# A change to a kernel

A Trainium2 kernel in Tile for eight cores. Each change is traced through the code before it is run; then its result is given, and at the end why.

## The inputs

From the reference program:

~~~python
kernel_name = 'mk_sandwich_d1_jaxref_r4_60825c'
~~~

The reference program's inputs, by name, type and shape, before any split over the cores:

~~~text
L0_attn_hidden_states: bfloat16 [4, 1024, 512]
L0_attn_Wq: bfloat16 [2048, 512]
L0_attn_bq: bfloat16 [2048]
L0_attn_Wk: bfloat16 [512, 512]
L0_attn_bk: bfloat16 [512]
L0_attn_Wv: bfloat16 [512, 512]
L0_attn_bv: bfloat16 [512]
L0_attn_Wo: bfloat16 [512, 2048]
L0_ffn_gate_w: bfloat16 [32, 512]
L0_ffn_bias_corr: bfloat16 [32]
L0_ffn_up_w: bfloat16 [32, 256, 512]
L0_ffn_down_w: bfloat16 [32, 512, 256]
L0_ffn_shared_up_w: bfloat16 [1024, 512]
L0_ffn_shared_down_w: bfloat16 [512, 1024]
~~~

## The kernel

This version passes the check below.

~~~python
import contextlib
import numpy as np
import concourse.bass as bass
import concourse.tile as tile
from concourse import mybir
from concourse.libnrt import PhysicalAddress, get_dma_mask_from_physical, logical_to_physical_core_id
F = mybir.dt.float32
B = mybir.dt.bfloat16
U32 = mybir.dt.uint32
A = mybir.AluOpType
AF = mybir.ActivationFunctionType
X = mybir.AxisListType.X
PSUM = bass.MemoryType.PSUM
POOL = mybir.EngineType.Pool
GROUPS = [list(range(8))]
PAD = -(2.0 ** 99)
HIT = -(2.0 ** 100)
def input_shard_spec():
    c8 = ("core_a", "core_b", "hbm")
    return {
        "L0_attn_hidden_states": (("core_a", "core_b"), "hbm", None),
        "L0_attn_Wq": (c8, None),
        "L0_attn_Wo": (None, c8),
        "L0_ffn_up_w": (c8, None, None),
        "L0_ffn_down_w": (c8, None, None),
        "L0_ffn_shared_up_w": (c8, None),
        "L0_ffn_shared_down_w": (None, c8),
    }
def _phys(arm, rank):
    return logical_to_physical_core_id(arm.logical - arm.logical % 8 + rank)
def _mask(arm, src, dst):
    return get_dma_mask_from_physical(_phys(arm, src), _phys(arm, dst))
def _send(cc, arm, dst_rank, out_ap, in_ap, sem):
    pa = PhysicalAddress.from_phys(_phys(arm, dst_rank))
    cc.remote_dma(out_ap, in_ap, remote_sem=sem, pid=pa.pnc, routing_id=pa.rid,
                  dma_engine_mask=_mask(arm, arm.logical % 8, dst_rank))
def _constants():
    p = np.arange(128)
    e, rt = p // 32, p % 32
    c = {}
    c["ident"] = np.eye(128)
    c["tri"] = (p[:, None] <= p[None, :])
    same = e[:, None] == e[None, :]
    c["pre"] = same & (rt[:, None] < rt[None, :])
    c["inc"] = same & (rt[:, None] <= rt[None, :])
    c["iota"] = np.tile(np.arange(256)[None, :], (128, 1))
    c["row"] = np.stack([512 * (rt // 4) + 256 * (rt % 4 // 2), rt % 2], 1)
    cb = np.concatenate([np.asarray(v, np.float32) for v in c.values()], 1)
    cols, off = {}, 0
    for k, v in c.items():
        cols[k] = (off, v.shape[1])
        off += v.shape[1]
    f = {}
    f["slot"] = p[:, None] + 128 * np.arange(2)[None, :]
    f["trash"] = 3840.0 + p[:, None] + 128 * (np.arange(8)[None, :] % 2)
    cf = np.concatenate([np.asarray(v, np.float32) for v in f.values()], 1)
    off = 0
    for k, v in f.items():
        cols[k] = (off, v.shape[1])
        off += v.shape[1]
    return cb, cf, cols
def kernel(tc, ins, outs):
    import ml_dtypes
    nc = tc.nc
    V = nc.vector
    i = {k[3:]: v[tuple(slice(None) for _ in v.shape)] for k, v in ins.items()}
    out = outs[0][:, :, :]
    xin = i["attn_hidden_states"]
    cb_, cf_, ccol = _constants()
    ctb = nc.inline_tensor(cb_.astype(ml_dtypes.bfloat16), name="ctb")
    ctf = nc.inline_tensor(cf_, name="ctf")
    xg = nc.dram_tensor("xg", [4096, 512], B)
    dense = nc.dram_tensor("dense", [4096 + 256, 512], B)
    with contextlib.ExitStack() as st:
        sb = st.enter_context(tc.tile_pool(name="sb", bufs=1))
        wk = st.enter_context(tc.tile_pool(name="wk", bufs=2))
        ps = st.enter_context(tc.tile_pool(name="ps", bufs=1, space=PSUM))
        def trp():
            return ps.tile([128, 8, 128], B, name="tr", tag="mm", bufs=4)
        def mmp(shape):
            return ps.tile(shape, F, name="mm", tag="mm", bufs=4)
        def pair(which):
            return ps.tile([128, 2, 512], F, name="pr" + which, tag="pr" + which)
        def after(dma, ins):
            tc.add_manual_dep(dma.ins, ins.ins.name,
                              mybir.DependencyInfo(mybir.DependencyClass.Sync, mybir.DependencyReason.DATA),
                              reason="the send takes the DMA engines first")
        def transpose8(blocks, dst, eng):
            tp = trp()
            for n, b_ in enumerate(blocks):
                nc.tensor.transpose(tp[:, n, :], b_, ident)
            n = len(blocks)
            if eng == "a":
                nc.scalar.copy(dst, tp[:, 0:n, :])
            else:
                V.tensor_copy(dst, tp[:, 0:n, :])
        nc.scalar.preload_act_table_set("natural_log_exp_and_others")
        x = sb.tile([128, 4, 512], B, name="x")
        cst = sb.tile([128, cb_.shape[1]], B, name="cst")
        csf = sb.tile([128, cf_.shape[1]], F, name="csf")
        early = sb.tile([128, 16384], B, name="early", tag="FIN")
        def part_of(o, cnt, pat=None, **kw):
            ap = early[:, o:o + cnt]
            return ap.rearrange(pat, **kw) if pat else ap
        xnT = part_of(0, 2048, "p (a f) -> p a f", a=4)
        wkvn = part_of(2048, 4096, "p (n a f) -> p n a f", n=2, a=4)
        wkv = part_of(6144, 4096, "p (n a f) -> p n a f", n=2, a=4)
        wqs = part_of(10240, 1024)
        won = part_of(11264, 1024, "p (a f) -> p a f", a=4)
        sun = part_of(12288, 512)
        sdn = part_of(12800, 512, "p (a f) -> p a f", a=4)
        wqn = part_of(13312, 1024, "p (a f) -> p a f", a=2)
        xT = part_of(14336, 2048, "p (t a f) -> p t a f", t=4, a=4)
        eun = sb.tile([128, 4, 2, 512], B, name="eun", tag="HS")
        edn = sb.tile([128, 4, 4, 256], B, name="edn", tag="YE")
        ld = nc.sync.dma_start
        la = nc.scalar.dma_start
        for t in range(4):
            ld(out=x[:, t, :], in_=xin[0, t * 128:(t + 1) * 128, :])
        la(out=cst[:], in_=ctb[:])
        la(out=wqn, in_=i["attn_Wq"].rearrange("(h p) c -> p h c", p=128))
        gwn = sb.tile([32, 512], B, name="gwn")
        la(out=gwn[:], in_=i["ffn_gate_w"])
        ld(out=wkvn[:, 0], in_=i["attn_Wk"].rearrange("(j p) c -> p j c", p=128))
        ld(out=wkvn[:, 1], in_=i["attn_Wv"].rearrange("(j p) c -> p j c", p=128))
        brow = sb.tile([2, 1024], B, name="brow")
        nc.gpsimd.memset(brow[:, 0:512], 1.0)
        bqn = sb.tile([16, 128], B, name="bqn")
        gbr = sb.tile([1, 32], B, name="gbr")
        nc.gpsimd.dma_start(out=brow[0:1, 0:512], in_=i["attn_bk"].unsqueeze(0))
        nc.gpsimd.dma_start(out=brow[0:1, 512:1024], in_=i["attn_bv"].unsqueeze(0))
        ld(out=won, in_=i["attn_Wo"].rearrange("(o p) e -> p o e", p=128))
        ld(out=sun, in_=i["ffn_shared_up_w"])
        ld(out=sdn, in_=i["ffn_shared_down_w"].rearrange("(o p) e -> p o e", p=128))
        nc.gpsimd.dma_start(out=bqn[:], in_=i["attn_bq"].rearrange("(h d) -> h d", d=128))
        nc.gpsimd.dma_start(out=gbr[:], in_=i["ffn_bias_corr"].unsqueeze(0))
        nc.gpsimd.dma_start(out=csf[:], in_=ctf[:])
        zero = sb.tile([128, 544], B, name="zero")
        nc.gpsimd.memset(zero[:], 0.0)
        def C(name):
            o, n = ccol[name]
            return (csf if name in ("slot", "trash") else cst)[:, o:o + n]
        ident = C("ident")
        iota = C("iota")
        ones = sb.tile([128, 128], B, name="ones")
        V.memset(ones[:], 1.0)
        def const(v, name):
            t_ = sb.tile([128, 1], F, name=name)
            V.memset(t_[:], v)
            return t_
        eps5, eps6, neg1 = const(1e-5, "eps5"), const(1e-6, "eps6"), const(-1.0, "neg1")
        def ln_stats(src, name):
            s6 = wk.tile([128, 6], F, name=name + "6", tag="s6")
            V.bn_stats(s6[:], src)
            mv = wk.tile([128, 2], F, name=name + "mv", tag="mv")
            V.bn_aggr(mv[:], s6[:])
            rs = wk.tile([128, 1], F, name=name + "rs", tag="rs")
            nc.scalar.activation(rs[:], mv[:, 1:2], AF.Ln, bias=eps5[:])
            nc.scalar.activation(rs[:], rs[:], AF.Exp, scale=-0.5)
            return mv, rs
        xn = sb.tile([128, 4, 512], B, name="xn", tag="N")
        def ln1(t):
            mv, rs = ln_stats(x[:, t, :], f"l1{t}")
            V.tensor_scalar(xn[:, t, :], x[:, t, :], mv[:, 0:1], rs[:], A.subtract, A.mult)
            transpose8([xn[:, t, cc * 128:cc * 128 + 128] for cc in range(4)],
                       xnT[:, :, t * 128:t * 128 + 128], "a")
        big = sb.tile([128, 16384], B, name="big", tag="BIG")
        sqT = big[:, 0:8192].rearrange("p (h f) -> p h f", h=16)
        wqT = big[:, 8192:16384].rearrange("p (h c f) -> p h c f", h=16, c=4)
        for t in range(4):
            transpose8([x[:, t, cc * 128:cc * 128 + 128] for cc in range(4)], xT[:, t], "a")
        ln1(0)
        transpose8([wqn[:, h, cc * 128:cc * 128 + 128] for h in range(2) for cc in range(4)],
                   wqs.rearrange("p (h f) -> p h f", f=128), "v")
        wqd = big[:, 8192:16384].rearrange("p (r f) -> p r f", r=8)
        with tc.collective(replica_groups=GROUPS, shared_outs=[wqd], sems=1, stream="wq") as cc_:
            (s0,) = cc_.sems
            inc = cc_.remote_dma_broadcast_einops(wqd, wqs, remote_sem=s0, repeat="R p f -> S p R f")
            wq_sent = cc_.last_trigger
            cc_.wait_inc(s0, inc, acquire=[wqd])
        after(ld(out=eun[:], in_=i["ffn_up_w"].rearrange("e (h p) d -> p e h d", p=128)), wq_sent)
        after(ld(out=edn[:], in_=i["ffn_down_w"].rearrange("e (o p) h -> p e o h", p=128)), wq_sent)
        for t in range(1, 4):
            ln1(t)
        wkT, wvT = wkv[:, 0], wkv[:, 1]
        for n, wT in ((0, wkT), (1, wvT)):
            for a in range(2):
                transpose8([wkvn[:, n, j, cc * 128:cc * 128 + 128] for cc in (2 * a, 2 * a + 1) for j in range(4)],
                           wT[:, 2 * a:2 * a + 2, :], "av"[a])
        gwp = trp()
        for cc in range(4):
            nc.tensor.transpose(gwp[:, cc, 0:32], gwn[:, cc * 128:cc * 128 + 128], ident[0:32, 0:32])
        gwT = sb.tile([128, 4, 32], B, name="gwT")
        V.tensor_copy(gwT[:], gwp[:, 0:4, 0:32])
        bvp = mmp([128, 512])
        nc.tensor.matmul(bvp[:], lhsT=ones[0:1, :], rhs=brow[0:1, 512:1024], start=True, stop=True)
        bvb = sb.tile([128, 4, 128], F, name="bvb")
        nc.scalar.copy(bvb[:].rearrange("p g e -> p (g e)"), bvp[:])
        sk = sb.tile([128, 4, 512], B, name="sk", tag="S")
        vx = sb.tile([128, 4, 4, 129], B, name="vx", tag="T")
        nc.gpsimd.memset(vx[:, :, :, 128:129], 1.0)
        for t in range(4):
            kp = mmp([128, 512])
            for cc in range(4):
                nc.tensor.matmul(kp[:], lhsT=xnT[:, cc, t * 128:t * 128 + 128], rhs=wkT[:, cc, :], start=cc == 0, stop=False)
            nc.tensor.matmul(kp[:], lhsT=ones[0:2, :], rhs=brow[:, 0:512], start=False, stop=True)
            ek = wk.tile([128, 512], B, name="ek", tag="em")
            nc.scalar.activation(ek[:], kp[:], AF.Exp, bias=neg1[:])
            V.scalar_tensor_tensor(out=sk[:, t, :], in0=ek[:], scalar=1.0, in1=kp[:], op0=A.min, op1=A.max)
            vp = mmp([128, 512])
            for cc in range(4):
                nc.tensor.matmul(vp[:], lhsT=xnT[:, cc, t * 128:t * 128 + 128], rhs=wvT[:, cc, :], start=cc == 0, stop=cc == 3)
            V.tensor_tensor(vx[:, t, :, 0:128], vp[:].rearrange("p (g e) -> p g e", g=4), bvb[:], A.add)
        kvs = sb.tile([128, 516], B, name="kvs")
        for g2 in range(2):
            kvp = mmp([128, 2, 129])
            for gg in range(2):
                g = g2 * 2 + gg
                for t in range(4):
                    nc.tensor.matmul(kvp[:, gg, :], lhsT=sk[:, t, g * 128:g * 128 + 128], rhs=vx[:, t, g, :], start=t == 0, stop=t == 3)
            if g2:
                V.tensor_copy(kvs[:, g2 * 258:g2 * 258 + 258], kvp[:].rearrange("p g e -> p (g e)"))
            else:
                nc.scalar.copy(kvs[:, g2 * 258:g2 * 258 + 258], kvp[:].rearrange("p g e -> p (g e)"))
        kvr = sb.tile([128, 516], B, name="kvr")
        with tc.collective(replica_groups=GROUPS, shared_outs=[kvr[:]], sems=1, stream="kv") as cc_:
            (s0,) = cc_.sems
            for arm in tc.SwitchCoreId([POOL], n=128):
                r_ = arm.logical % 8
                _send(cc_, arm, r_ ^ 1, kvr[:], kvs[:], s0)
                cc_.wait_inc(s0, _mask(arm, r_ ^ 1, r_).bit_count(), acquire=[kvr[:]])
        wst = sb.tile([128, 8, 1152], B, name="wst", tag="WO")
        sst = sb.tile([128, 8, 1024], B, name="sst")
        wos = sb.tile([128, 1152], B, name="wos")
        sos = sb.tile([128, 1024], B, name="sos")
        transpose8([won[:, ob, h * 128:h * 128 + 128] for h in range(2) for ob in range(4)],
                   wos[:, 0:1024].rearrange("p (h f) -> p h f", f=128), "v")
        transpose8([sun[:, cc * 128:cc * 128 + 128] for cc in range(4)] + [sdn[:, ob, :] for ob in range(4)],
                   sos[:].rearrange("p (h f) -> p h f", f=128), "a")
        wgp = mmp([128, 2, 32])
        for h in range(2):
            for ob in range(4):
                nc.tensor.matmul(wgp[:, h, :], lhsT=won[:, ob, h * 128:h * 128 + 128], rhs=gwT[:, ob, :], start=ob == 0, stop=ob == 3)
        wgo = wos[:, 1024:1152].rearrange("p (h a f) -> p h a f", h=2, a=2)
        V.tensor_copy(wgo[:, :, 0, :], wgp[:])
        V.tensor_tensor(wgo[:, :, 1, :], wgp[:], wgo[:, :, 0, :], A.subtract)
        with tc.collective(replica_groups=GROUPS, shared_outs=[wst[:]], sems=1, stream="wo") as cc_:
            (s0,) = cc_.sems
            inc = cc_.remote_dma_broadcast_einops(wst[:], wos[:], remote_sem=s0, repeat="R p f -> S p R f")
            cc_.wait_inc(s0, inc, acquire=[wst[:]])
        with tc.collective(replica_groups=GROUPS, shared_outs=[sst[:]], sems=1, stream="sh") as cc_:
            (s0,) = cc_.sems
            inc = cc_.remote_dma_broadcast_einops(sst[:], sos[:], remote_sem=s0, repeat="R p f -> S p R f")
            wo_sent = cc_.last_trigger
            cc_.wait_inc(s0, inc, acquire=[sst[:]])
        dflat = dense[:, :].rearrange("(a b) c -> a (b c)", b=34).rearrange("a (n f) -> a n f", n=32)
        for n in range(4):
            after(ld(out=dflat[:, 8 * n:8 * n + 8, :], in_=zero[:].unsqueeze(1).broadcast_to([128, 8, 544])), wo_sent)
        def woT(h):
            return wst[:, h // 2, (h % 2) * 512:(h % 2) * 512 + 512]
        def wg(h):
            return wst[:, h // 2, 1024 + (h % 2) * 64:1024 + (h % 2) * 64 + 64]
        def suT(hb, cc):
            return sst[:, hb, cc * 128:cc * 128 + 128]
        def sdT(hb):
            return sst[:, hb, 512:1024]
        bqp = trp()
        nc.tensor.transpose(bqp[:, 0, 0:16], bqn[:], ident[0:16, 0:16])
        bq = sb.tile([128, 16], F, name="bq")
        bq1 = sb.tile([128, 16], F, name="bq1")
        V.tensor_copy(bq[:], bqp[:, 0, 0:16])
        V.tensor_scalar(bq1[:], bq[:], 1.0, None, A.add)
        kv = sb.tile([128, 4, 129], B, name="kv")
        ksb = sb.tile([128, 4, 128], B, name="ksb")
        def qhead(h):
            qp = mmp([128, 512])
            for cc in range(4):
                nc.tensor.matmul(qp[:], lhsT=wqT[:, h, cc, :], rhs=xnT[:, cc, :], start=cc == 0, stop=cc == 3)
            eq = wk.tile([128, 512], B, name="eq", tag="eq", bufs=3)
            nc.scalar.activation(eq[:], qp[:], AF.Exp, bias=bq[:, h:h + 1])
            em = wk.tile([128, 512], B, name="em", tag="em")
            V.tensor_scalar(em[:], eq[:], 1.0, None, A.min)
            V.scalar_tensor_tensor(out=sqT[:, h, :], in0=qp[:], scalar=bq1[:, h:h + 1], in1=em[:], op0=A.add, op1=A.max)
        rr = {}
        def norm(j):
            np_ = pair("n")
            for a in range(2):
                nc.tensor.matmul(np_[:, a, :], lhsT=ksb[:, j // 2, :], rhs=sqT[:, 2 * j + a, :], start=True, stop=True)
            r = rr[j] = wk.tile([128, 2, 512], F, name="r", tag="r")
            nc.scalar.activation(r[:], np_[:], AF.Ln, bias=eps6[:])
            nc.scalar.activation(r[:], r[:], AF.Exp, scale=-1.0)
        def attend(j):
            ap_ = pair("a")
            for a in range(2):
                nc.tensor.matmul(ap_[:, a, :], lhsT=kv[:, j // 2, 0:128], rhs=sqT[:, 2 * j + a, :], start=True, stop=True)
            V.tensor_tensor(sqT[:, 2 * j:2 * j + 2, :], ap_[:], rr[j][:], A.mult)
        AHEAD = 1
        for j in range(8 + AHEAD + 1):
            if j == AHEAD:
                V.tensor_tensor(kv[:].rearrange("p g e -> p (g e)"), kvs[:], kvr[:], A.add)
                V.tensor_copy(ksb[:], kv[:, :, 128:129].broadcast_to([128, 4, 128]))
            if j < 8:
                qhead(2 * j)
                qhead(2 * j + 1)
            if AHEAD <= j < 8 + AHEAD:
                norm(j - AHEAD)
            if j > AHEAD:
                attend(j - AHEAD - 1)
        gbp = mmp([128, 2, 32])
        nc.tensor.matmul(gbp[:, 0, :], lhsT=ones[0:1, :], rhs=gbr[:], start=True, stop=True)
        for cc in range(4):
            nc.tensor.matmul(gbp[:, 1, :], lhsT=ones[:], rhs=gwT[:, cc, :], start=cc == 0, stop=cc == 3)
        gbg = sb.tile([128, 2, 32], F, name="gbg")
        V.tensor_copy(gbg[:], gbp[:])
        gb, gsum = gbg[:, 0, :], gbg[:, 1, :]
        lxp = mmp([128, 4, 32])
        lx = sb.tile([128, 4, 32], F, name="lx")
        for t in range(4):
            for cc in range(4):
                nc.tensor.matmul(lxp[:, t, :], lhsT=xT[:, t, cc, :], rhs=gwT[:, cc, :], start=cc == 0, stop=cc == 3)
        V.tensor_copy(lx[:], lxp[:])
        x1 = sb.tile([128, 4, 512], F, name="x1")
        x1n = sb.tile([128, 4, 512], B, name="x1n", tag="S")
        x1T = sb.tile([128, 4, 512], B, name="x1T", tag="T")
        mall = sb.tile([128, 32, 4], B, name="mall")
        wall = sb.tile([128, 32, 4], B, name="wall")
        gsp = sb.tile([128, 4, 12], F, name="gsp")
        mkp = sb.tile([128, 4, 36], F, name="mkp")
        m8 = sb.tile([128, 2, 4, 8], F, name="m8")
        nc.gpsimd.memset(gsp[:], PAD)
        nc.gpsimd.memset(mkp[:], PAD)
        cs = sb.tile([128, 4], F, name="cs")
        xgp = xg[:, :].rearrange("(r h p b) c -> h r p (b c)", r=8, h=2, b=2)
        zps = {}
        def proj(t):
            zps[t] = pair("na"[t % 2])
            for h in range(16):
                at = sqT[:, h, t * 128:t * 128 + 128]
                nc.tensor.matmul(zps[t][:, 0, :], lhsT=at, rhs=woT(h), start=h == 0, stop=h == 15)
                last = nc.tensor.matmul(zps[t][:, 1, 0:64], lhsT=at, rhs=wg(h), start=h == 0, stop=h == 15)
            return last
        def norms(t):
            zp, lz = zps[t][:, 0, :], zps[t][:, 1, 0:64]
            u = x1[:, t, :]
            st_ = {}
            def stats(src, k):
                s6 = wk.tile([128, 6], F, name=f"s6{k}{t}", tag="s6")
                V.bn_stats(s6[:], src)
                yield
                mv = wk.tile([128, 2], F, name=f"mv{k}{t}", tag="mv" + k)
                V.bn_aggr(mv[:], s6[:])
                rs = wk.tile([128, 1], F, name=f"rs{k}{t}", tag="rs" + k)
                nc.scalar.activation(rs[:], mv[:, 1:2], AF.Ln, bias=eps5[:])
                nc.scalar.activation(rs[:], rs[:], AF.Exp, scale=-0.5)
                st_[k] = mv, rs
                yield
            yield from stats(zp, "a")
            mv, rs = st_["a"]
            V.scalar_tensor_tensor(out=u, in0=zp, scalar=rs[:], in1=x[:, t, :], op0=A.mult, op1=A.add)
            yield
            yield from stats(u, "b")
            mv2, rs2 = st_["b"]
            lg = wk.tile([128, 32], F, name="lg", tag="lg")
            V.scalar_tensor_tensor(out=lg[:], in0=lz[:, 0:32], scalar=rs[:], in1=lx[:, t, :], op0=A.mult, op1=A.add)
            yield
            V.scalar_tensor_tensor(out=lg[:], in0=lz[:, 32:64], scalar=rs[:], in1=lg[:], op0=A.mult, op1=A.add)
            yield
            V.scalar_tensor_tensor(out=lg[:], in0=gsum, scalar=mv2[:, 0:1], in1=lg[:], op0=A.mult, op1=A.subtract)
            nc.scalar.activation(exs[:, t, :], lg[:], AF.Exp, scale=rs2[:])
            yield
            nr = wk.tile([128, 1], F, name="nr", tag="nr")
            V.scalar_tensor_tensor(out=nr[:], in0=mv2[:, 0:1], scalar=-1.0, in1=rs2[:], op0=A.mult, op1=A.mult)
            nc.scalar.activation(x1n[:, t, :], u, AF.Identity, scale=rs2[:], bias=nr[:])
            yield
            V.tensor_tensor(cs[:, t:t + 1], mv[:, 0:1], rs[:], A.mult)
            yield
        def route(t):
            ex = exs[:, t, :]
            sc = wk.tile([128, 32], F, name="sc", tag="sc")
            V.tensor_scalar(ex, ex, 1.0, None, A.add)
            yield
            V.reciprocal(sc[:], ex)
            yield
            scc = wk.tile([128, 32], F, name="scc", tag="scc")
            V.tensor_tensor(scc[:], sc[:], gb, A.add)
            yield
            v4 = scc[:].rearrange("p (g k) -> p g k", k=4)
            mx = wk.tile([128, 8, 2], F, name="mx", tag="mx")
            sm = wk.tile([128, 8, 2], F, name="sm", tag="sm")
            V.tensor_tensor(mx[:], v4[:, :, 0:2], v4[:, :, 2:4], A.max)
            V.tensor_tensor(sm[:], v4[:, :, 0:2], v4[:, :, 2:4], A.add)
            yield
            ga = wk.tile([128, 8], F, name="ga", tag="ga")
            gm = wk.tile([128, 8], F, name="gm", tag="gm")
            V.tensor_tensor(ga[:], mx[:, :, 0], mx[:, :, 1], A.add)
            V.tensor_tensor(gm[:], sm[:, :, 0], sm[:, :, 1], A.max)
            yield
            V.tensor_tensor(gsp[:, t, 0:8], ga[:], gm[:], A.max)
            yield
            V.max(m8[:, 0, t, :], gsp[:, t, :])
            yield
            V.memset(m8[:, 0, t, 4:8], PAD)
            yield
            gr = wk.tile([128, 12], F, name="gr", tag="gr")
            V.match_replace(gr[:], m8[:, 0, t, :], gsp[:, t, :], HIT)
            yield
            V.scalar_tensor_tensor(out=mkp[:, t, 0:32].rearrange("p (g k) -> p g k", k=4),
                                   in0=gr[:, 0:8].unsqueeze(2).broadcast_to([128, 8, 4]), scalar=HIT,
                                   in1=v4, op0=A.is_equal, op1=A.mult)
            yield
            V.max(m8[:, 1, t, :], mkp[:, t, :])
            yield
            V.memset(m8[:, 1, t, 4:8], PAD)
            yield
            mr = wk.tile([128, 36], F, name="mr", tag="mr")
            V.match_replace(mr[:], m8[:, 1, t, :], mkp[:, t, :], HIT)
            yield
            w = wk.tile([128, 32], F, name="w", tag="w")
            ss = wk.tile([128, 2], F, name="ss", tag="ss")
            V.scalar_tensor_tensor(out=w[:], in0=mr[:, 0:32], scalar=HIT, in1=sc[:], op0=A.is_equal, op1=A.mult, accum_out=ss[:, 0:1])
            V.tensor_scalar(mall[:, :, t], mr[:, 0:32], HIT, None, A.is_equal)
            yield
            V.tensor_scalar(ss[:, 0:1], ss[:, 0:1], 1e-20, None, A.add)
            yield
            V.reciprocal(ss[:, 1:2], ss[:, 0:1])
            yield
            V.tensor_scalar(wall[:, :, t], w[:], ss[:, 1:2], 2.5, A.mult, A.mult)
            yield
        def together(*gens):
            gens = list(gens)
            while gens:
                for g in list(gens):
                    if next(g, gens) is gens:
                        gens.remove(g)
        def spread(a):
            with tc.collective(replica_groups=GROUPS, shared_outs=[xg[:, :]], sems=1, stream=f"xg{a}") as cc_:
                (s0,) = cc_.sems
                inc = cc_.remote_dma_broadcast_einops(xgp[a], x1n[:, 2 * a:2 * a + 2, :].rearrange("p t c -> p (t c)"), remote_sem=s0,
                                                      repeat="R p f -> S R p f", exact_deps=True)
                cc_.wait_inc(s0, inc, acquire=[xgp[a]])
        exs = sb.tile([128, 4, 32], F, name="exs")
        euT = sb.tile([128, 4, 2, 4, 128], B, name="euT")
        edT = sb.tile([128, 4, 2, 512], B, name="edT")
        xx = sb.tile([128, 8192], B, name="xx", tag="WO")
        xe = xx[:, 0:4096].rearrange("p (s f) -> p s f", s=8)
        xeT = xx[:, 4096:8192].rearrange("p (e c f) -> p e c f", e=4, c=4)
        hs = sb.tile([128, 8, 512], B, name="hs", tag="HS")
        def blocks(n):
            e = n // 2
            tp = trp()
            if n % 2 == 0:
                src = [eun[:, e, hb, cc * 128:cc * 128 + 128] for hb in range(2) for cc in range(4)]
                dst = euT[:, e, :, :, :].rearrange("p h c f -> p (h c) f")
            else:
                src = [edn[:, e, ob, hb * 128:hb * 128 + 128] for hb in range(2) for ob in range(4)]
                dst = edT[:, e, :, :].rearrange("p h (o f) -> p (h o) f", f=128)
            for k, b_ in enumerate(src):
                nc.tensor.transpose(tp[:, k, :], b_, ident)
            return lambda: nc.scalar.copy(dst, tp[:])
        def share_up(hb):
            up = mmp([128, 512])
            for cc in range(4):
                nc.tensor.matmul(up[:], lhsT=suT(hb, cc), rhs=x1T[:, cc, :], start=cc == 0, stop=cc == 3)
            rl = wk.tile([128, 512], B, name="rl2", tag="em")
            nc.scalar.activation(rl[:], up[:], AF.Relu)
            V.scalar_tensor_tensor(out=hs[:, hb, :], in0=up[:], scalar=0.0, in1=rl[:], op0=A.max, op1=A.mult)
        st.enter_context(tc.manual_schedule(engines={mybir.EngineType.PE, mybir.EngineType.Activation, mybir.EngineType.DVE}))
        proj(0)
        proj(1)
        together(norms(0))
        proj(2)
        together(norms(1), route(0))
        spread(0)
        proj(3)
        together(norms(2), route(1))
        cp_ = [blocks(n) for n in range(4)]
        n3, r2 = norms(3), route(2)
        for _ in range(3):
            next(n3)
            next(r2)
        cp_[0]()
        together(n3, r2)
        spread(1)
        cp_[1]()
        cp_.append(blocks(4))
        cp_[2]()
        cp_.append(blocks(5))
        cp_[3]()
        cp_.append(blocks(6))
        cp_[4]()
        cp_.append(blocks(7))
        cp_[5]()
        together(route(3))
        cwp = mmp([128, 2, 128])
        nc.tensor.matmul(cwp[:, 0, :], lhsT=mall[:].rearrange("p e t -> p (e t)"), rhs=C("tri"), start=True, stop=True)
        nc.tensor.matmul(cwp[:, 1, :], lhsT=wall[:].rearrange("p e t -> p (e t)"), rhs=ident, start=True, stop=True)
        cw = sb.tile([128, 2, 128], B, name="cw")
        V.tensor_copy(cw[:], cwp[:])
        win = sb.tile([128, 2, 128], B, name="win")
        with tc.collective(replica_groups=GROUPS, shared_outs=[win[:]], sems=1, stream="wt") as cc_:
            (s0,) = cc_.sems
            inc = cc_.remote_dma_broadcast_einops(win[:].rearrange("p a f -> p (a f)"), cw[:].rearrange("p a f -> p (a f)"), remote_sem=s0,
                                                  rearrange="R (S e t) f -> S (e R t) f", sizes=dict(e=4, t=4))
            cc_.wait_inc(s0, inc, acquire=[win[:]])
        cp_[6]()
        cp_[7]()
        for t in range(4):
            transpose8([x1n[:, t, cc * 128:cc * 128 + 128] for cc in range(4)], x1T[:, :, t * 128:t * 128 + 128], "a")
        cin, wsl = win[:, 0, :], win[:, 1, :]
        cpp = mmp([128, 2])
        nc.tensor.matmul(cpp[:, 0:1], lhsT=C("pre"), rhs=cin[:, 127:128], start=True, stop=True)
        nc.tensor.matmul(cpp[:, 1:2], lhsT=C("inc"), rhs=cin[:, 127:128], start=True, stop=True)
        cpi = sb.tile([128, 2], F, name="cpi")
        V.tensor_copy(cpi[:], cpp[:])
        oa = sb.tile([128, 256], B, name="oa")
        oh = sb.tile([128, 256], B, name="oh")
        cpb = sb.tile([128, 128], B, name="cpb")
        nc.scalar.activation(cpb[:], ones[:], AF.Copy, scale=cpi[:, 0:1])
        V.tensor_scalar(oa[:], iota, cpi[:, 1:2], None, A.is_ge)
        V.scalar_tensor_tensor(out=oh[:], in0=iota, scalar=cpi[:, 0:1], in1=oa[:], op0=A.is_ge, op1=A.subtract)
        il = sb.tile([128, 8], F, name="il")
        rowf = sb.tile([128, 8], F, name="rowf")
        gidx = sb.tile([128, 8], U32, name="gidx")
        def ohs(s):
            e, hf = s // 2, s % 2
            return oh[32 * e:32 * e + 32, hf * 128:hf * 128 + 128], slice(32 * e, 32 * e + 32)
        for s in range(8):
            l_, pr = ohs(s)
            gp = mmp([128, 130])
            tp_ = (pr.start, 0)
            nc.tensor.matmul(gp[:, 0:128], lhsT=l_, rhs=cin[pr, :], start=True, stop=False, tile_position=tp_)
            nc.tensor.matmul(gp[:, 0:128], lhsT=l_, rhs=cpb[pr, :], start=False, stop=True, tile_position=tp_)
            nc.tensor.matmul(gp[:, 128:130], lhsT=l_, rhs=C("row")[pr, :], start=True, stop=True, tile_position=tp_)
            j1 = wk.tile([128, 128], B, name="j1", tag="j1")
            V.tensor_scalar(j1[:], gp[:, 0:128], C("slot")[:, s % 2:s % 2 + 1], 0.0, A.is_le, A.add, accum_out=il[:, s:s + 1])
            V.tensor_scalar(rowf[:, s:s + 1], il[:, s:s + 1], 2.0, gp[:, 128:129], A.mult, A.add)
            V.tensor_tensor(gidx[:, s:s + 1], rowf[:, s:s + 1], gp[:, 129:130], A.add)
            nc.gpsimd.indirect_dma_start(out=xe[:, s, :], out_offset=None, in_=xg[:, :],
                                         in_offset=bass.IndirectOffsetOnAxis(ap=gidx[:, s:s + 1], axis=0))
        share_up(0)
        share_up(1)
        ws = sb.tile([128, 8], F, name="ws")
        for e in range(4):
            gq = mmp([128, 2, 128])
            for hf in range(2):
                s = 2 * e + hf
                l_, pr = ohs(s)
                nc.tensor.matmul(gq[:, hf, :], lhsT=l_, rhs=wsl[pr, :], start=True, stop=True, tile_position=(pr.start, 0))
                j2 = wk.tile([128, 128], F, name="j2", tag="j2")
                V.scalar_tensor_tensor(out=j2[:], in0=iota[:, 0:128], scalar=il[:, s:s + 1], in1=gq[:, hf, :], op0=A.is_equal, op1=A.mult, accum_out=ws[:, s:s + 1])
        inv = sb.tile([128, 8], F, name="inv")
        sidx = sb.tile([128, 8], U32, name="sidx")
        V.tensor_scalar(inv[:], il[:], 128.0, None, A.is_ge)
        V.tensor_tensor(inv[:], inv[:], C("trash"), A.mult)
        V.tensor_tensor(sidx[:], inv[:], gidx[:], A.add)
        share_up(2)
        ht = sb.tile([128, 4, 2, 256], B, name="ht", tag="N")
        ye = sb.tile([128, 8, 512], B, name="ye", tag="YE")
        def fetch(e):
            for hf in range(2):
                transpose8([xe[:, e * 2 + hf, cc * 128:cc * 128 + 128] for cc in range(4)],
                           xeT[:, e, :, hf * 128:hf * 128 + 128], "va"[hf])
        def up_e(e):
            hp = mmp([128, 2, 256])
            for hb in range(2):
                for cc in range(4):
                    nc.tensor.matmul(hp[:, hb, :], lhsT=euT[:, e, hb, cc, :], rhs=xeT[:, e, cc, :], start=cc == 0, stop=cc == 3)
            rl = wk.tile([128, 2, 256], B, name="rl", tag="em")
            nc.scalar.activation(rl[:], hp[:], AF.Relu)
            V.scalar_tensor_tensor(out=ht[:, e, :, :], in0=hp[:], scalar=0.0, in1=rl[:], op0=A.max, op1=A.mult)
        def down_e(e):
            yp = pair("na"[e % 2])
            first = None
            for hf in range(2):
                s = e * 2 + hf
                for hb in range(2):
                    nc.tensor.matmul(yp[:, hf, :], lhsT=ht[:, e, hb, hf * 128:hf * 128 + 128], rhs=edT[:, e, hb, :], start=hb == 0, stop=hb == 1)
                nc.scalar.activation(ye[:, s, :], yp[:, hf, :], AF.Copy, scale=ws[:, s:s + 1])
                sc_ = nc.gpsimd.indirect_dma_start(out=dense[:, :], out_offset=bass.IndirectOffsetOnAxis(ap=sidx[:, s:s + 1], axis=0),
                                                   in_=ye[:, s, :], in_offset=None, compute_op=A.add)
                if hf:
                    tc.declare_no_dep(sc_.ins, first.ins, reason="the two halves of an expert hold different tokens")
                first = sc_
        fetch(0)
        share_up(3)
        up_e(0)
        fetch(1)
        share_up(4)
        up_e(1)
        down_e(0)
        fetch(2)
        share_up(5)
        up_e(2)
        down_e(1)
        fetch(3)
        share_up(6)
        up_e(3)
        down_e(2)
        share_up(7)
        down_e(3)
        spp = [pair("n"), pair("a")]
        sps = []
        for t in range(4):
            sp = spp[t // 2][:, t % 2, :]
            for hb in range(8):
                nc.tensor.matmul(sp, lhsT=hs[:, hb, t * 128:t * 128 + 128], rhs=sdT(hb), start=hb == 0, stop=False)
            sps.append(sp)
        part = sb.tile([128, 2, 8, 1024], B, name="part", tag="BIG")
        dv = dense[0:4096, :].rearrange("(s h p b) c -> h s p (b c)", s=8, h=2, b=2)
        with tc.collective(replica_groups=GROUPS, shared_outs=[part[:]], sems=2, stream="rs") as cc_:
            for a in range(2):
                inc = cc_.remote_dma_broadcast_einops(part[:, a], dv[a], remote_sem=cc_.sems[a], rearrange="R S p f -> S p R f")
                cc_.wait_inc(cc_.sems[a], inc, acquire=[part[:, a]])
        fin = early[:].rearrange("p (r f) -> p r f", r=8)
        ov = out.rearrange("b s c -> (b s) c").rearrange("(r t p) c -> t p r c", t=4, p=128)
        with tc.collective(replica_groups=GROUPS, shared_outs=[fin[:, 1:8, :]], sems=4, stream="out") as cc_:
            for t in range(4):
                sp = sps[t]
                for r_ in range(8):
                    nc.tensor.matmul(sp, lhsT=ident, rhs=part[:, t // 2, r_, (t % 2) * 512:(t % 2) * 512 + 512], start=False, stop=r_ == 7)
                mv, rs = ln_stats(sp, f"l4{t}")
                nm = wk.tile([128, 1], F, name="nm", tag="nm")
                V.tensor_tensor(nm[:], mv[:, 0:1], rs[:], A.mult)
                zz = wk.tile([128, 512], F, name="zz", tag="r")
                V.scalar_tensor_tensor(out=zz[:], in0=sp, scalar=rs[:], in1=x1[:, t, :], op0=A.mult, op1=A.add)
                V.scalar_tensor_tensor(out=nm[:], in0=nm[:], scalar=-1.0, in1=cs[:, t:t + 1], op0=A.mult, op1=A.subtract)
                cols = slice(t * 512, t * 512 + 512)
                nc.scalar.activation(fin[:, 0, cols], zz[:], AF.Identity, bias=nm[:])
                for arm in tc.SwitchCoreId([POOL], n=128):
                    r_ = arm.logical % 8
                    if r_:
                        _send(cc_, arm, 0, fin[:, r_, cols], fin[:, 0, cols], cc_.sems[t])
                    else:
                        if t == 0:
                            cc_.wait_entry_barrier(synchronizes=[fin[:, 1:8, :]])
                        cc_.wait_inc(cc_.sems[t], sum(_mask(arm, k, 0).bit_count() for k in range(1, 8)), acquire=[fin[:, 1:8, cols]])
                nc.sync.dma_start(out=ov[t], in_=fin[:, :, cols])
~~~

## The check

Each version is built for the chip and then run in the instruction-level simulator with its race detector on. The run must end, and the outputs must be finite and agree with the reference within bounds. A version can fail by a data race, a semaphore race, a deadlock, NaN or inf, wrong values, a read of memory that it has not written, or a refusal by the build. The simulator fills memory that was never written with NaN and refuses most reads of bytes that still belong to an earlier tile. Tile gives a tile its slot at its first write; tiles of one tag take their slots in the order in which the code first writes them, while other ready work may be reordered; a deadlock over slots is found when the kernel is built.

## Change 1, to the kernel above

~~~diff
--- before.py
+++ after.py
@@ -505,7 +505,9 @@
         cp_[6]()
         cp_[7]()
         for t in range(4):
-            transpose8([x1n[:, t, cc * 128:cc * 128 + 128] for cc in range(4)], x1T[:, :, t * 128:t * 128 + 128], "a")
+            transpose8([x1n[:, t, cc * 128:cc * 128 + 128] for cc in range(4)], x1T[:, :, t * 128:t * 128 + 128], "av"[t % 2])
+        share_up(0)
+        share_up(1)
         cin, wsl = win[:, 0, :], win[:, 1, :]
         cpp = mmp([128, 2])
         nc.tensor.matmul(cpp[:, 0:1], lhsT=C("pre"), rhs=cin[:, 127:128], start=True, stop=True)
@@ -524,30 +526,34 @@
         def ohs(s):
             e, hf = s // 2, s % 2
             return oh[32 * e:32 * e + 32, hf * 128:hf * 128 + 128], slice(32 * e, 32 * e + 32)
+        for e in range(4):
+            gp = mmp([128, 2, 130])
+            for hf in range(2):
+                l_, pr = ohs(2 * e + hf)
+                tp_ = (pr.start, 0)
+                nc.tensor.matmul(gp[:, hf, 0:128], lhsT=l_, rhs=cin[pr, :], start=True, stop=False, tile_position=tp_)
+                nc.tensor.matmul(gp[:, hf, 0:128], lhsT=l_, rhs=cpb[pr, :], start=False, stop=True, tile_position=tp_)
+                nc.tensor.matmul(gp[:, hf, 128:130], lhsT=l_, rhs=C("row")[pr, :], start=True, stop=True, tile_position=tp_)
+            for hf in range(2):
+                s = 2 * e + hf
+                j1 = wk.tile([128, 128], B, name="j1", tag="j1")
+                V.tensor_scalar(j1[:], gp[:, hf, 0:128], C("slot")[:, hf:hf + 1], 0.0, A.is_le, A.add, accum_out=il[:, s:s + 1])
+            s2 = slice(2 * e, 2 * e + 2)
+            V.scalar_tensor_tensor(out=rowf[:, s2], in0=il[:, s2], scalar=2.0, in1=gp[:, :, 128], op0=A.mult, op1=A.add)
+            V.tensor_tensor(gidx[:, s2], rowf[:, s2], gp[:, :, 129], A.add)
+            for s in (2 * e, 2 * e + 1):
+                nc.gpsimd.indirect_dma_start(out=xe[:, s, :], out_offset=None, in_=xg[:, :],
+                                             in_offset=bass.IndirectOffsetOnAxis(ap=gidx[:, s:s + 1], axis=0))
+        ws = sb.tile([128, 8], F, name="ws")
+        gqs = [pair("n"), pair("a")]
+        def gq(s):
+            return gqs[s // 4][:, s // 2 % 2, s % 2 * 128:s % 2 * 128 + 128]
         for s in range(8):
             l_, pr = ohs(s)
-            gp = mmp([128, 130])
-            tp_ = (pr.start, 0)
-            nc.tensor.matmul(gp[:, 0:128], lhsT=l_, rhs=cin[pr, :], start=True, stop=False, tile_position=tp_)
-            nc.tensor.matmul(gp[:, 0:128], lhsT=l_, rhs=cpb[pr, :], start=False, stop=True, tile_position=tp_)
-            nc.tensor.matmul(gp[:, 128:130], lhsT=l_, rhs=C("row")[pr, :], start=True, stop=True, tile_position=tp_)
-            j1 = wk.tile([128, 128], B, name="j1", tag="j1")
-            V.tensor_scalar(j1[:], gp[:, 0:128], C("slot")[:, s % 2:s % 2 + 1], 0.0, A.is_le, A.add, accum_out=il[:, s:s + 1])
-            V.tensor_scalar(rowf[:, s:s + 1], il[:, s:s + 1], 2.0, gp[:, 128:129], A.mult, A.add)
-            V.tensor_tensor(gidx[:, s:s + 1], rowf[:, s:s + 1], gp[:, 129:130], A.add)
-            nc.gpsimd.indirect_dma_start(out=xe[:, s, :], out_offset=None, in_=xg[:, :],
-                                         in_offset=bass.IndirectOffsetOnAxis(ap=gidx[:, s:s + 1], axis=0))
-        share_up(0)
-        share_up(1)
-        ws = sb.tile([128, 8], F, name="ws")
-        for e in range(4):
-            gq = mmp([128, 2, 128])
-            for hf in range(2):
-                s = 2 * e + hf
-                l_, pr = ohs(s)
-                nc.tensor.matmul(gq[:, hf, :], lhsT=l_, rhs=wsl[pr, :], start=True, stop=True, tile_position=(pr.start, 0))
-                j2 = wk.tile([128, 128], F, name="j2", tag="j2")
-                V.scalar_tensor_tensor(out=j2[:], in0=iota[:, 0:128], scalar=il[:, s:s + 1], in1=gq[:, hf, :], op0=A.is_equal, op1=A.mult, accum_out=ws[:, s:s + 1])
+            nc.tensor.matmul(gq(s), lhsT=l_, rhs=wsl[pr, :], start=True, stop=True, tile_position=(pr.start, 0))
+        for s in range(8):
+            j2 = wk.tile([128, 128], F, name="j2", tag="j2")
+            V.scalar_tensor_tensor(out=j2[:], in0=iota[:, 0:128], scalar=il[:, s:s + 1], in1=gq(s), op0=A.is_equal, op1=A.mult, accum_out=ws[:, s:s + 1])
         inv = sb.tile([128, 8], F, name="inv")
         sidx = sb.tile([128, 8], U32, name="sidx")
         V.tensor_scalar(inv[:], il[:], 128.0, None, A.is_ge)
@@ -582,29 +588,26 @@
                     tc.declare_no_dep(sc_.ins, first.ins, reason="the two halves of an expert hold different tokens")
                 first = sc_
         fetch(0)
-        share_up(3)
         up_e(0)
         fetch(1)
-        share_up(4)
         up_e(1)
         down_e(0)
         fetch(2)
-        share_up(5)
         up_e(2)
         down_e(1)
         fetch(3)
-        share_up(6)
         up_e(3)
         down_e(2)
-        share_up(7)
+        share_up(3)
         down_e(3)
-        spp = [pair("n"), pair("a")]
+        for hb in range(4, 8):
+            share_up(hb)
         sps = []
         for t in range(4):
-            sp = spp[t // 2][:, t % 2, :]
+            sp = mmp([128, 512])
             for hb in range(8):
-                nc.tensor.matmul(sp, lhsT=hs[:, hb, t * 128:t * 128 + 128], rhs=sdT(hb), start=hb == 0, stop=False)
-            sps.append(sp)
+                nc.tensor.matmul(sp[:], lhsT=hs[:, hb, t * 128:t * 128 + 128], rhs=sdT(hb), start=hb == 0, stop=False)
+            sps.append(sp[:])
         part = sb.tile([128, 2, 8, 1024], B, name="part", tag="BIG")
         dv = dense[0:4096, :].rearrange("(s h p b) c -> h s p (b c)", s=8, h=2, b=2)
         with tc.collective(replica_groups=GROUPS, shared_outs=[part[:]], sems=2, stream="rs") as cc_:
~~~

### Trace

1. The diff, hunk by hunk.
 - x1T transposes: the copy engine becomes `"av"[t % 2]`; tag `mm`, tile `x1T`.
 - `share_up(0)`, `share_up(1)` move ahead of `cpp`; `mm`, `em`, `hs[:, 0:2]`.
 - The position loop runs per expert: `gp = mmp([128, 2, 130])`, with two-column `rowf` and `gidx` writes; the gathers follow per expert.
 - The weight picks move from `mmp([128, 2, 128])` to `gqs = [pair("n"), pair("a")]`; eight matmuls, then eight DVE reads.
 - `share_up(3)` goes between `down_e(2)` and `down_e(3)`; 4 to 7 come after it.
 - `sps` move from the two pairs to four `mmp([128, 512])` tiles.
 - No semaphore, collective or wait is edited.

2. Transposes. For t=1 and t=3, `V.tensor_copy(dst, tp[:, 0:n, :])` reads bf16 PSUM and writes bf16 SBUF. The Trainium skill's PSUM page allows VectorE reads of any dtype there, and its narrow-write warning concerns outputs in PSUM, which this is not. The four destinations are disjoint 128-column ranges of `x1T`, and each `tp` is a separate one-bank tile (8·128·2 = 2048 bytes). The two engines therefore share no bank.

3. Moved `share_up(0)` and `share_up(1)`. Are all inputs written? `x1T` is completed by the four copies just above. `sst` is filled by the "sh" collective, whose `wait_inc` acquires it, long before. `hs` shares tag `HS` with `eun`; the last reader of `eun` is `blocks(6)`, issued on PE before `cwp`. So for its slot the first write of `hs` waits on earlier PE work.
 Can the fixed engine orders form a cycle? PE: transposes, up0, up1, cpp. ACT: `cp_[6]`, `cp_[7]`, copies 0 and 2, two Relu, then `cpb`. DVE: copies 1 and 3, two products, then `cpi`. Each engine waits only for items earlier in this common sequence. The `win` exchange needs `cw`, which is produced before all of it. No cycle exists.

4. `mm` slots around here, with four slots. Calling the transposes T0 to T3 on slots 0 to 3, and if the slots pass on in that order, up0 takes 0, up1 takes 1, cpp takes 2, gp0 takes 3, gp1 takes 0, gp2 takes 1, gp3 takes 2. Before T0, the blocks copies up to `cp_[7]()` and the `cw` copy have been issued, so all old holders are released by earlier instructions. In that order gp0 waits for copy T3, gp1 for the product of up0, gp3 for the `cpi` copy. All precede the gp work on DVE.

5. `gp` layout. 2·130·4 = 1040 bytes, inside one 2 KiB bank. hf=0 writes columns 0–127 with start, accumulates cpb, then writes 128–129 with start; hf=1 writes 130–257, accumulates, then 258–259.
 Does a later start spoil an open sum? The Trainium skill states that `first_mm` clears bits over the bank but not data. Sequence: the hf=0 sum is stopped before the row matmul starts; the hf=1 start sets bits for its columns and the very next matmul adds to them; only then does the last start come. No group is open when another starts. The values survive for DVE.
 Row tiles: both halves have `pr.start` = 32e, the same row tile, and different e use different `mm` slots. The different-row-tile collision on one bank does not arise.

6. `gp` readers. For e=0: j1 with slot column 0 gives `il[:, 0]`, hf=1 with slot column 1 gives `il[:, 1]`. For e=2, s=4 and 5; for e=3, s=6 and 7. Formerly the column was `s % 2`, equal to hf.
 `rowf[:, s2] = il[:, s2]*2 + gp[:, :, 128]`: all operands are [128, 2], the last with step 130. There is one PSUM tensor input, as the two-PSUM-input rule demands. `gidx[:, s2]` adds `gp[:, :, 129]`, again one PSUM input, with a U32 SBUF output. The arithmetic is the same per element: 2·il plus both row terms, small integers exact in fp32. The DVE read of il just after its accumulator write is a same-engine hazard that the skill says needs a wait; Tile tracks `accum_out` as a write of `il` and emits it.
 Each gather reads `gidx[:, s:s+1]`, written just above, and fills `xe[:, s, :]` for s = 0..7 exactly once.

7. `gq(s)` banks. s=0,1: pair n, bank 0, columns 0–127 and 128–255. s=2,3: pair n, bank 1. s=4,5: pair a, bank 0. s=6,7: pair a, bank 1. Row tile of s is 32·(s//2), so each bank sees exactly one row tile. This matters because eight matmuls now go back to back with four tile positions, which the skill says may not meet in one bank; they do not.
 Does s=1's start harm s=0? s=0 is a complete single matmul, and only its bits are cleared, not its data.
 Might DVE read `gq(0)` while PE writes `gq(1)` in the same bank? The read is written after all eight matmuls, and Tile serialises two engines on the same bank of a tensor. The read waits for both writes, so there is no collision.
 Output: `ws[:, s]` from iota, `il[:, s]` and weights, the same formula; `j2` rotates over two buffers.

8. Pair slots. `prn` previously held `zps[2]` and `pra` held `zps[3]`; their readers, `norms(2)` and `norms(3)`, end before `route(3)`. Next users: `down_e(0)` on n and `down_e(1)` on a. The j2 reads are on DVE before `fetch(0)`, while `down_e(0)` on PE comes after. They need only the gq matmuls already issued, so the slot frees. First-write order on both tags follows the code. Only written columns are read.

9. Expert section. Are all hb blocks still made? 0 and 1 early, 2 after `sidx`, 3 after `down_e(2)`, 4 to 7 in the loop: eight in all, before the `sps` matmuls that read `hs[:, hb]`. `fetch` and `up_e` use `mm` tiles released by their own copies. Removing `share_up` between them takes away no wait that others rely on, because Tile derives dependencies from accesses.

10. `sps` on `mm`. share_up(4..7) hold the four slots; `sps[0]` waits for the DVE product of up4, and `sps[3]` for up7. Those products are on DVE before anything that needs `sps`. All four slots then stay held until the end: is another `mm` tile wanted later? The final loop uses `ident`, `part`, `ln_stats`, `nm`, `zz` and `fin`, none in PSUM tag `mm`. No slot deadlock occurs.
 Each sp is 512·4 = 2048 bytes, one whole bank. hb=0 starts and every later matmul, including `rhs=part` with `start=False`, adds. Nobody else uses that bank between them, so the bits survive. `sps.append(sp[:])` hands an AP to `matmul`, `bn_stats` and `in0=sp`, as the former slice did. DVE reading sp t while PE adds to sp t+1 touches different banks.
 PSUM total: 4 + 2 + 2 = 8 banks, unchanged.

11. Weighing. The riskiest new access is the run of eight row-tiled matmuls into the shared pairs; `gqs[s // 4][:, s // 2 % 2, ...]` closes it by giving each row tile its own bank. Second is the permanent holding of all `mm` slots by `sps`, closed by the final loop taking none. No fault was found, and the forecast is a pass.

Verdict before the run: it passes the check (chance of passing: 92 in 100).

### Result

The version passed the check.

## Why change 1 passed

A near version failed with a data race:

~~~text
concourse.bass_interp.WorkerRaceCondition: Worker process crashed during simulation: 1 (exit code 1), 2 (exit code 1), 3 (exit code 1), 4 (exit code 1), 5 (exit code 1), 6 (exit code 1), 7 (exit code 1), 8 (exit code 1)
[cut]
~~~

From that version to this one (the hunks that bear on the fault; one other is left out):

~~~diff
--- before.py
+++ after.py
@@ -527,25 +527,32 @@
             e, hf = s // 2, s % 2
             return oh[32 * e:32 * e + 32, hf * 128:hf * 128 + 128], slice(32 * e, 32 * e + 32)
+        for e in range(4):
+            gp = mmp([128, 2, 130])
+            for hf in range(2):
+                l_, pr = ohs(2 * e + hf)
+                tp_ = (pr.start, 0)
+                nc.tensor.matmul(gp[:, hf, 0:128], lhsT=l_, rhs=cin[pr, :], start=True, stop=False, tile_position=tp_)
+                nc.tensor.matmul(gp[:, hf, 0:128], lhsT=l_, rhs=cpb[pr, :], start=False, stop=True, tile_position=tp_)
+                nc.tensor.matmul(gp[:, hf, 128:130], lhsT=l_, rhs=C("row")[pr, :], start=True, stop=True, tile_position=tp_)
+            for hf in range(2):
+                s = 2 * e + hf
+                j1 = wk.tile([128, 128], B, name="j1", tag="j1")
+                V.tensor_scalar(j1[:], gp[:, hf, 0:128], C("slot")[:, hf:hf + 1], 0.0, A.is_le, A.add, accum_out=il[:, s:s + 1])
+            s2 = slice(2 * e, 2 * e + 2)
+            V.scalar_tensor_tensor(out=rowf[:, s2], in0=il[:, s2], scalar=2.0, in1=gp[:, :, 128], op0=A.mult, op1=A.add)
+            V.tensor_tensor(gidx[:, s2], rowf[:, s2], gp[:, :, 129], A.add)
+            for s in (2 * e, 2 * e + 1):
+                nc.gpsimd.indirect_dma_start(out=xe[:, s, :], out_offset=None, in_=xg[:, :],
+                                             in_offset=bass.IndirectOffsetOnAxis(ap=gidx[:, s:s + 1], axis=0))
+        ws = sb.tile([128, 8], F, name="ws")
+        gqs = [pair("n"), pair("a")]
+        def gq(s):
+            return gqs[s // 4][:, s // 2 % 2, s % 2 * 128:s % 2 * 128 + 128]
         for s in range(8):
             l_, pr = ohs(s)
-            gp = mmp([128, 130])
-            tp_ = (pr.start, 0)
-            nc.tensor.matmul(gp[:, 0:128], lhsT=l_, rhs=cin[pr, :], start=True, stop=False, tile_position=tp_)
-            nc.tensor.matmul(gp[:, 0:128], lhsT=l_, rhs=cpb[pr, :], start=False, stop=True, tile_position=tp_)
-            nc.tensor.matmul(gp[:, 128:130], lhsT=l_, rhs=C("row")[pr, :], start=True, stop=True, tile_position=tp_)
-            j1 = wk.tile([128, 128], B, name="j1", tag="j1")
-            V.tensor_scalar(j1[:], gp[:, 0:128], C("slot")[:, s % 2:s % 2 + 1], 0.0, A.is_le, A.add, accum_out=il[:, s:s + 1])
-            V.tensor_scalar(rowf[:, s:s + 1], il[:, s:s + 1], 2.0, gp[:, 128:129], A.mult, A.add)
-            V.tensor_tensor(gidx[:, s:s + 1], rowf[:, s:s + 1], gp[:, 129:130], A.add)
-            nc.gpsimd.indirect_dma_start(out=xe[:, s, :], out_offset=None, in_=xg[:, :],
-                                         in_offset=bass.IndirectOffsetOnAxis(ap=gidx[:, s:s + 1], axis=0))
-        ws = sb.tile([128, 8], F, name="ws")
-        gq = pair("n")[:].rearrange("p a (b f) -> p (a b) f", f=128)
-        for s in range(8):
-            l_, pr = ohs(s)
-            nc.tensor.matmul(gq[:, s, :], lhsT=l_, rhs=wsl[pr, :], start=True, stop=True, tile_position=(pr.start, 0))
+            nc.tensor.matmul(gq(s), lhsT=l_, rhs=wsl[pr, :], start=True, stop=True, tile_position=(pr.start, 0))
         for s in range(8):
             j2 = wk.tile([128, 128], F, name="j2", tag="j2")
-            V.scalar_tensor_tensor(out=j2[:], in0=iota[:, 0:128], scalar=il[:, s:s + 1], in1=gq[:, s, :], op0=A.is_equal, op1=A.mult, accum_out=ws[:, s:s + 1])
+            V.scalar_tensor_tensor(out=j2[:], in0=iota[:, 0:128], scalar=il[:, s:s + 1], in1=gq(s), op0=A.is_equal, op1=A.mult, accum_out=ws[:, s:s + 1])
         inv = sb.tile([128, 8], F, name="inv")
         sidx = sb.tile([128, 8], U32, name="sidx")
~~~

The easiest place to break is the run of eight row-tiled weight matmuls, which have no wait between them. Expert e uses row tile 32e. The Trainium skill's PSUM page says different row tiles may not access one PSUM bank at the same time, and that software must keep them apart. The Tile rules add that two TensorE instructions get queue order only, which is not enough across row tiles.

Here `gqs[s // 4][:, s // 2 % 2, ...]` gives s=0,1 bank 0 of pair n, s=2,3 bank 1, s=4,5 bank 0 of pair a, and s=6,7 bank 1. Each bank sees one row tile.

The near version wrote `gq = pair("n")[:].rearrange("p a (b f) -> p (a b) f", f=128)`. That puts s=0..3 (row tiles 0 and 32) in bank 0 and s=4..7 (64 and 96) in bank 1. Its `WorkerRaceCondition` names no pair; s=1 with s=2, or s=5 with s=6, is the likely one. In the kernel before the change, each expert had its own `mmp([128, 2, 128])`, so no tile took two row tiles. The `gp` loop also differs between the two versions, but the near version's `gp` lines are those of that kernel, which passes.

On a chip the near version is not run; the skill records error 1004 or silently wrong sums for such writes.

The trace in hindsight. The forecast was right. Step 7 decided it: it listed the bank and row tile of each s and found one row tile per bank.

Step 8 is false where it says the j2 reads "need only the gq matmuls already issued". They also read `il[:, s:s+1]`, which the `j1` instructions write earlier on DVE, so its conclusion about slots holds. Step 9 is inexact where it says that `fetch` and `up_e` use `mm` tiles "released by their own copies": the `hp` tile of `up_e` is released by its Relu and its DVE product. Nothing in the forecast turns on that.

The pass settles, at the build, the doubts over slots in steps 4, 8 and 10 and, for the simulator, that over the shared `gp` bank in step 5. No step rested on left-out lines.

To carry over. When row-tiled matmuls of several tile positions are packed into shared PSUM tiles, compute the bank, quadrant and row tile of every output, and check that matmuls in flight together never bring two row tiles of one tiling mode to one bank and quadrant.
